# A change to a kernel

A Trainium2 kernel in raw Bass. Each change is traced through the code before it is run; then its result is given, and at the end why.

## The inputs

From the reference program:

~~~python
kernel_name = 'mk_gnn_preln_d1_gnn_r8_ac0864'
_drawn_inputs = setup_inputs
def setup_inputs(seed: int=0):
    np.random.seed(seed)
    _w = jnp.asarray
    def _rec_inputs():
        import jax
        import jax.numpy as jnp
        _gk = jax.random.key(seed)
        x = -0.0005121 + 1.001 * jax.random.normal(jax.random.fold_in(_gk, 1), (12500, 64), jnp.float32)
        src = jax.random.randint(jax.random.fold_in(_gk, 2), (200000,), 0, 12500, jnp.int32)
        dst = jnp.minimum((12500 * jax.random.uniform(jax.random.fold_in(_gk, 3), (200000,)) ** 2.0).astype(jnp.int32), 99999)
        _o = jnp.argsort(dst, stable=True)
        src = src[_o]
        dst = dst[_o]
        return (x, src, dst)
    x, src, dst = _rec_inputs()
    def _L0_gnn_setup():
        import jax, jax.numpy as jnp
        import numpy as np
        N_NODES = 6250
        N_EDGES = 100000
        D_FEAT = 64
        D_HID = 128
        key = jax.random.key(seed)
        k_hid, k_w1, k_w2, k_src, k_dst = jax.random.split(key, 5)
        hid = jax.random.normal(k_hid, (N_NODES, D_FEAT), dtype=jnp.float32)
        W1 = jax.random.normal(k_w1, (2 * D_FEAT, D_HID), dtype=jnp.float32) * (1.0 / np.sqrt(2 * D_FEAT))
        b1 = jnp.zeros((D_HID,), dtype=jnp.float32)
        W2 = jax.random.normal(k_w2, (D_HID, D_FEAT), dtype=jnp.float32) * (1.0 / np.sqrt(D_HID))
        b2 = jnp.zeros((D_FEAT,), dtype=jnp.float32)
        src_idx = jax.random.randint(k_src, (N_EDGES,), 0, N_NODES, dtype=jnp.int64 if jax.config.jax_enable_x64 else jnp.int32)
        dst_idx = jax.random.randint(k_dst, (N_EDGES,), 0, N_NODES, dtype=jnp.int64 if jax.config.jax_enable_x64 else jnp.int32)
        return {'hid': hid, 'W1': W1, 'b1': b1, 'W2': W2, 'b2': b2, 'src_idx': src_idx, 'dst_idx': dst_idx}
    _L0_gnn_all = _L0_gnn_setup()
    _L0_gnn_in = {k: v for k, v in _L0_gnn_all.items() if k in ('W1', 'b1', 'W2', 'b2')}
    del _L0_gnn_all
    return {'x': x, 'src': src, 'dst': dst, 'L0_gnn_W1': _L0_gnn_in['W1'], 'L0_gnn_b1': _L0_gnn_in['b1'], 'L0_gnn_W2': _L0_gnn_in['W2'], 'L0_gnn_b2': _L0_gnn_in['b2']}
def setup_inputs(seed=0):
    import zlib
    import numpy as np
    out = dict(_drawn_inputs(seed))
    spreads = {'L0_gnn_b1': (0.0, 0.1), 'L0_gnn_b2': (0.0, 0.1)}
    factors = {}
    for name, (base, spread) in spreads.items():
        noise = np.random.default_rng([zlib.crc32(name.encode()), seed]).standard_normal(out[name].shape)
        drawn = base * np.exp(spread * noise) if base else spread * noise
        out[name] = jnp.asarray(drawn.astype(out[name].dtype))
    for name, factor in factors.items():
        out[name] = (out[name] * factor).astype(out[name].dtype)
    return out
~~~

## The kernel

This version passes the check below. Parts that the changes do not touch are left out, as marked.

~~~python
from contextlib import ExitStack
import concourse.bass as bass
from concourse import mybir
F32 = mybir.dt.float32
BF16 = mybir.dt.bfloat16
I32 = mybir.dt.int32
ALU = mybir.AluOpType
ACT = mybir.ActivationFunctionType
AX = mybir.AxisListType
NODES, FEAT, HID, EDGES = 12500, 64, 128, 200000
EPS = 1e-5
NP = 125
# ... lines 13 to 15 left out
SPLIT = 112
XT = 20
# ... lines 18 to 41 stand in the diff
    q_table = nc.dram_tensor("q_table", [NODES + WIN, HID], F32).ap()
    ctx = ExitStack()
    with ctx:
        def sb(name, shape, dt=F32):
            return ctx.enter_context(nc.sbuf_tensor(name, shape, dt))
        def sem(name):
            return ctx.enter_context(nc.semaphore(name))
        def sems(names):
            return [sem(n) for n in names.split()]
# ... lines 51 to 61 stand in the diff
        def of_area(rows, at, k, cols, **dims):
            return area[0:rows, at + k * cols:at + (k + 1) * cols].rearrange("p (a b) -> p a b", **dims)
# ... lines 64 to 70 left out
        acc = sb("acc", [128, ACOLS])
        NE = QT * QE
        src_i, dst_i, src_f, dst_f = (acc[:, k * NE:(k + 1) * NE] for k in range(4))
        src_i, dst_i = (a.bitcast(I32).rearrange("p (t e) -> p t e", t=QT) for a in (src_i, dst_i))
        src_f, dst_f = (a.rearrange("p (t e) -> p t e", t=QT) for a in (src_f, dst_f))
        low = sb("low", [128, QT])
        high = sb("high", [128, QT])
        span = sb("span", [128, QT])
        spans_i = sb("spans_i", [1, QT * 128], I32)
        widest = sb("widest", [1, 1], I32)
# ... lines 81 to 116 stand in the diff
        consts, pads, w1_zero, zeroed, w_in, b1_in, w2_in, b2_in, src_in, dst_in, q_pad = sems(
            "consts pads w1_zero zeroed w_in b1_in w2_in b2_in src_in dst_in q_pad")
        dst_cast, src_cast, low_done, base_psum, base_done, windows, dst_psum, src_psum, dst_table, src_table = sems(
            "dst_cast src_cast low_done base_psum base_done windows dst_psum src_psum dst_table src_table")
        x_in = [sem(f"x_in{n}") for n in range(LOADS)]
        total_done, mean_done, centred_done, sq_done, ss_done, std_done, rstd_done, h_done = sems(
            "total_done mean_done centred_done sq_done ss_done std_done rstd_done h_done")
        ht_psum, ht_done, p_psum, q_psum, p_staged, q_staged = sems("ht_psum ht_done p_psum q_psum p_staged q_staged")
        p_out, q_out = ([sem(f"{table}_out{k}") for k in range(STAGES)] for table in "pq")
# ... lines 126 to 159 stand in the diff
            with eng.If(most_nodes < WIN):
                fast()
            with eng.Else():
                general()
# ... lines 164 to 169 left out
        def items(eng, per_quad, per_window, after=None):
            count_items = eng.alloc_register("items")
            eng.reg_mov(count_items, 1)
            eng.wait_ge(windows_counted, 1)
            with eng.Fori(0, QUADS) as n:
                if per_quad:
                    per_quad(n)
                quad_windows = eng.value_load(windows_of[0:1, bass.ds(n, 1)], min_val=0, max_val=MOST)
                with eng.Fori(0, quad_windows) as j:
                    per_window(n, j, eng.snap(count_items))
                    eng.reg_add(count_items, count_items, 1)
                if after:
                    after(n)
# ... lines 183 to 190 stand in the diff
                at = (QT - 1) * 128 * QE
                rows = FULL - (QT - 1) * 128
                sp.dma_start(to[:, 0:QT - 1, :],
# ... lines 194 to 199 stand in the diff
                s = slice(n * XT, (n + 1) * XT)
                sp.dma_start(xs[0:SPLIT, s, :], x_v[0:SPLIT, s, :]).then_inc(x_in[n], 16)
                sp.dma_start(xs[SPLIT:NP, s, :], x_v[SPLIT:NP, s, :]).then_inc(x_in[n], 16)
# ... lines 203 to 209 left out
            for table, staged, stored, first in ((p_v, p_staged, p_out, 0), (q_v, q_staged, q_out, GROUPS)):
                for n in range(GROUPS):
# ... lines 212 to 214 left out
                    sp.dma_start(table[0:SPLIT, s, :], stage[k][0:SPLIT]).then_inc(stored[k], 16)
                    sp.dma_start(table[SPLIT:NP, s, :], stage[k][SPLIT:NP]).then_inc(stored[k], 16)
            for k in range(STAGES):
                sp.wait_ge(q_out[k], q_all_out[k])
# ... lines 219 to 231 stand in the diff
                    at = window_start(sp, low_n, j)
                    sp.wait_ge(item_done, m)
                    sp.dma_start(qw[:, 0, :], q_table[bass.ds(at, WIN), :]).then_inc(w_loaded, 16)
# ... lines 235 to 244 left out
            sp.wait_ge(out_done, 32 * (len(STORES) - 1))
        @block.gpsimd
        def _(pool):
# ... lines 248 to 255 stand in the diff
            nc.gpsimd.affine_select(out=ident[:, :], in_=ident[:, :], compare_op=ALU.not_equal, fill=1.0,
                                    base=0, pattern=[[-1, 128]], channel_multiplier=1).then_inc(consts, 1)
# ... lines 258 to 263 stand in the diff
            nc.gpsimd.iota(shift[:, :], pattern=[[WIN, MOST]], base=0, channel_multiplier=0,
                           allow_small_or_imprecise_dtypes=True).then_inc(consts, 1)
# ... lines 266 to 277 left out
                c = centred[n % CENTRED]
                nc.gpsimd.tensor_tensor(squares[:, n % 2], c, c, ALU.mult).then_inc(sq_done, 1)
# ... lines 280 to 310 stand in the diff
                nc.gpsimd.tensor_tensor(xs[:, s, :], xs[:, s, :], scaled[:, m], ALU.add).then_inc(added_done, 1)
        @block.scalar
        def _(act):
            nc.scalar.preload_act_table(ACT.Sqrt)
            act.dma_start(b1_all[:, :], b1.rearrange("(o h) -> o h", o=1).to_broadcast([NP, HID])).then_inc(b1_in, 16)
            act.wait_ge(w1_zero, 2)
# ... lines 317 to 325 stand in the diff
                                     scale=1.0 / FEAT).then_inc(std_done, 1)
            def ht_of(n):
# ... lines 328 to 344 left out
            for n in range(GROUPS + 2):
                if 1 <= n < GROUPS:
                    root_of(n)
                if 1 <= n <= GROUPS:
# ... lines 349 to 436 stand in the diff
                act.wait_ge(o_psum, b + 1)
                for t in range(BT):
# ... lines 439 to 441 left out
        def _(dve):
# ... lines 443 to 461 left out
            def rel_of(t):
                dve.wait_ge(dst_psum, t + 1)
                w = base[:, 128 * t:128 * (t + 1)].rearrange("e (o q) -> e o q", o=1)
# ... lines 465 to 471 stand in the diff
                dve.wait_ge(dst_cast, 1)
                nc.vector.tensor_reduce(high[:, 0:QT - 1], dst_f[:, 0:QT - 1, :], AX.X, ALU.max)
                nc.vector.scalar_tensor_tensor(real[:, :], dst_f[:, QT - 1, :], float(PAD), dst_f[:, QT - 1, :],
                                               ALU.is_lt, ALU.mult).then_inc(real_done, 1)
            def spans():
                dve.wait_ge(real_done, 1)
# ... lines 478 to 486 stand in the diff
                    sum_squares(n)
# ... lines 488 to 492 left out
                    normalise(n - 1)
# ... lines 494 to 499 stand in the diff
            nc.vector.tensor_reduce(widest[:, :], spans_i[:, 0:QUADS], AX.X, ALU.max).then_inc(widest_done, 1)
            dve.wait_ge(base_done, 1)
            nc.vector.tensor_copy(base_i[:, :], base[0:1, :]).then_inc(windows, 1)
            dve.wait_ge(b1_in, 16)
            for n in range(GROUPS):
# ... lines 505 to 510 left out
                for m, t, w in parts(GT):
                    nc.vector.tensor_tensor(stage[k][:, t:t + w, :],
                                            rows_bank[n % 2][m][0:NP, 0:HID * w].rearrange("p (t h) -> p t h", t=w),
                                            b1_all[:, :].unsqueeze(1).to_broadcast([NP, w, HID]),
# ... lines 515 to 576 stand in the diff
                nc.vector.tensor_scalar(windows_of[:, :], spans_i[:, :], WIN.bit_length() - 1, None,
# ... lines 578 to 585 left out
                def window_general(n, j, m):
                    low_n = dve.value_load(base_i[0:1, bass.ds(n, 1)], min_val=0, max_val=NODES - 1)
                    at = window_start(dve, low_n, j)
                    v, c = acc[:, bass.ds(at, WIN)], count[:, bass.ds(at, WIN)]
# ... lines 590 to 605 stand in the diff
                dve.sem_inc(all_added, 1)
# ... lines 607 to 609 left out
            for b in range(BATCHES):
# ... lines 611 to 613 left out
                for t in range(BT * b, BT * (b + 1)):
                    nc.vector.scalar_tensor_tensor(xs[:, t, :], bank[b % 8][0:NP, 128 * (t % BT):128 * (t % BT) + FEAT],
                                                   inverse[:, t:t + 1], xs[:, t, :],
                                                   ALU.mult, ALU.add).then_inc(res_done, 1)
        @block.tensor
# ... lines 619 to 628 stand in the diff
            def transpose_h(n):
# ... lines 630 to 632 left out
                for i in range(GT // 2):
                    last = nc.tensor.transpose(h_bank[i // 4][:, NP * (i % 4):NP * (i % 4 + 1)],
# ... lines 635 to 667 left out
            for n in range(GROUPS):
# ... lines 669 to 673 left out
                if n < QT:
# ... lines 675 to 678 left out
                    transposed(dst_f, n, bank[n % 2], dst_psum)
# ... lines 680 to 766 stand in the diff
            for b in range(BATCHES):
                if b >= 8:
                    if b - 8 in SHARED:
                        pe.wait_ge(scaled_done, BT * shared(b - 7))
                    else:
# ... lines 772 to 778 stand in the diff
    import numpy as _np
# ... lines 780 to 792 left out
~~~

## The check

Each version is built for the chip and then run in the instruction-level simulator with its race detector on. The run must end, and the outputs must be finite and agree with the reference within bounds. A version can fail by a data race, a semaphore race, a deadlock, NaN or inf, wrong values, a read of memory that it has not written, or a refusal by the build. The simulator fills memory that was never written with NaN and refuses most reads of bytes that still belong to an earlier tile.

## Change 1, to the kernel above

~~~diff
--- before.py
+++ after.py
@@ -18,24 +18,25 @@
 LOADS = NT // XT
 GC = GT * FEAT
 WIN = 128
-QE = 512
+ROWS = 125
+QE = 4 * ROWS
 QUADS = -(-EDGES // QE)
 FULL = EDGES // QE
 REST = EDGES - FULL * QE
-CHUNKS = -(-EDGES // 128)
+CHUNKS = -(-EDGES // ROWS)
 QT = -(-QUADS // 128)
-RING = 12
+RING = 16
+WINDOWS = 8
+FAR = 255.0
 PAD = 65535
 MOST = NODES // WIN + 2
 ACOLS = 12800
-LEAD = 9
-MEMBERS = 4
+MEMBERS = 3
 BT = 4
 BATCHES = NT // BT
 STORES = (0, 6, 12, 18, 23, BATCHES)
 SHARED = tuple(range(1, 22, 2))
 EARLY = 4
-LAG = 4
 CENTRED, HS, STAGES = 4, 3, 3
 def gnn_kernel(nc, x, src, dst, W1, b1, W2, b2, out):
     p_table = nc.dram_tensor("p_table", [NODES, HID], F32).ap()
@@ -51,11 +52,12 @@
         ident = sb("ident", [128, 128])
         ident16 = sb("ident16", [128, 128], BF16)
         columns = sb("columns", [128, WIN])
+        rows_f = sb("rows_f", [128, 1])
         ones16 = sb("ones16", [128, 1], BF16)
         w1 = sb("w1", [128, 2, 2, HID])
         b1_all = sb("b1_all", [NP, HID])
-        w2 = sb("w2", [HID, 128])
-        b2_row = sb("b2_row", [1, 128])
+        w2 = sb("w2", [HID, FEAT])
+        b2_row = sb("b2_row", [1, FEAT])
         xs = sb("xs", [NP, NT, FEAT])
         area = sb("area", [128, ACOLS])
         count = area[0:1, :]
@@ -81,36 +83,30 @@
         shift = sb("shift", [128, MOST])
         base = sb("base", [128, QT * 128])
         base_i = sb("base_i", [1, QT * 128], I32)
-        src_e = sb("src_e", [128, QT * QE], I32)
-        rel_e = sb("rel_e", [128, QT * QE])
-        idx = sb("idx", [128, RING, 4], I32)
+        src_e = sb("src_e", [128, QT * 512], I32)
+        rel_e = sb("rel_e", [128, QT * 512])
+        rel_q = sb("rel_q", [128, QT, QE], BF16)
         g = sb("g", [128, RING, 4 * HID])
-        qw = sb("qw", [WIN, RING, HID])
+        qw = sb("qw", [WIN, WINDOWS, HID])
         rows = g[:, :, :].rearrange("p k c -> p (k c)")
         scaled = rows[0:NP, :].rearrange("p (b t f) -> p b t f", t=BT, f=FEAT)
         centred = [rows[0:NP, k * GC:(k + 1) * GC].rearrange("p (t f) -> p t f", t=GT) for k in range(CENTRED)]
-        windows_of = g[0:1, 1, :].bitcast(I32)
         member = sb("member", [128, MEMBERS, 4, WIN])
+        windows_of = member[0:1, 1, :, :].rearrange("o c w -> o (c w)").bitcast(I32)
         squares = member[0:NP, 0:3, :, :].rearrange("p k c w -> p (k c w)")[:, 0:2 * GC] \
             .rearrange("p (k t f) -> p k t f", k=2, t=GT)
-        member16 = sb("member16", [128, MEMBERS, 4, WIN], BF16)
-        spread = sb("spread", [WIN, 2, 4, 128])
-        z = sb("z", [128, 2, 4 * HID])
-        r = sb("r", [128, 2, 4 * HID])
+        spread = sb("spread", [WIN, 2, 512])
         most, inverse = mean, total
         count_t = b1_all[:, 0:NT]
-        sums_u = w1[:, 0, :, :]
-        sums_c = spans_i.bitcast(F32)[:, :].rearrange("o (k w) -> o k w", w=WIN)
-        zeros = spread[:, 1, 3, :]
-        real = r[:, 0, :]
+        zeros = spread[:, 1, 384:512]
+        real = spread[:, 0, 0:QE]
         bank = [ctx.enter_context(nc.psum_tensor(f"bank{i}", [128, 512], F32)) for i in range(8)]
-        z_bank, u_bank, t_bank = bank[0:2], bank[2:4], [bank[4 + k][:, :].bitcast(BF16) for k in (0, 1)]
-        c_bank = bank[6:8]
+        z_bank, u_bank, row_bank = bank[0:2], bank[2:4], bank[4:6]
         h_bank, rows_bank = bank[0:2], [bank[2:5], bank[5:8]]
-        rows_ready, rows_in, rows_used, w_loaded, m_made, m_copied, m_turned, m_spread, q_spread, z_made, r_made, \
-            u_made, u_moved, c_moved, v_made, v_added, item_done, all_added = sems(
-                "rows_ready rows_in rows_used w_loaded m_made m_copied m_turned m_spread q_spread z_made r_made "
-                "u_made u_moved c_moved v_made v_added item_done all_added")
+        rows_in, rows_used, w_loaded, m_made, m_turned, m_spread, q_spread, z_made, r_made, \
+            u_made, v_added, item_done, all_added = sems(
+                "rows_in rows_used w_loaded m_made m_turned m_spread q_spread z_made r_made "
+                "u_made v_added item_done all_added")
         high_done, real_done, span_done, span_psum, span_done_i, widest_done, windows_shifted, windows_counted = sems(
             "high_done real_done span_done span_psum span_done_i widest_done windows_shifted windows_counted")
         eps_there = sem("eps_there")
@@ -126,34 +122,29 @@
         all_out = [32 * len(range(k, GROUPS, STAGES)) for k in range(STAGES)]
         q_all_out = [32 * len(range((k - GROUPS) % STAGES, GROUPS, STAGES)) for k in range(STAGES)]
         v_zero, count_zero = sems("v_zero count_zero")
-        idx_ready, member_done, member16_done, t_psum, c_psum, spread_done, zq_done, z_done, r_done, u_psum, v_psum, \
-            v_done, c_done, c_copied, u_copied = sems(
-                "idx_ready member_done member16_done t_psum c_psum spread_done zq_done z_done r_done u_psum v_psum "
-                "v_done c_done c_copied u_copied")
+        row_table, member_done, row_done, spread_done, zq_done, z_done, r_done, u_psum, v_done, c_done = sems(
+            "row_table member_done row_done spread_done zq_done z_done r_done u_psum v_done c_done")
         gathered = [sem(f"gathered{k}") for k in range(RING)]
-        window_in = [sem(f"window_in{k}") for k in range(RING)]
-        b2_zero, count_in, most_done, inverse_done, o_psum, scaled_done, added_done, res_done, out_done = sems(
-            "b2_zero count_in most_done inverse_done o_psum scaled_done added_done res_done out_done")
+        window_in = [sem(f"window_in{k}") for k in range(WINDOWS)]
+        count_in, most_done, inverse_done, o_psum, scaled_done, added_done, res_done, out_done = sems(
+            "count_in most_done inverse_done o_psum scaled_done added_done res_done out_done")
         block = ctx.enter_context(nc.Block())
         x_v = x.rearrange("(p t) f -> p t f", t=NT)
         out_v = out.rearrange("(p t) f -> p t f", t=NT)
         p_v = p_table.rearrange("(p t) h -> p t h", t=NT)
         q_v = q_table[0:NODES, :].rearrange("(p t) h -> p t h", t=NT)
         def columns_of(table, t):
-            return table[:, QE * t:QE * (t + 1)].rearrange("e (q c) -> e c q", c=4)
+            return table[0:ROWS, 512 * t:512 * (t + 1)].rearrange("e (q c) -> e c q", c=4)
         def tile_of(b):
-            return b[:, :].rearrange("e (c q) -> e c q", c=4)
+            return b[0:ROWS, :].rearrange("e (c q) -> e c q", c=4)
+        def chunk(of, k, c):
+            return of[:, k, ROWS * c:ROWS * (c + 1)]
+        def ones_and_zeros(k, c):
+            return member[0:ROWS, k, c, :].bitcast(BF16).rearrange("e (w h) -> e w h", h=2)[:, :, 1]
         def parts(rows):
             return [(m, 4 * m, min(4, rows - 4 * m)) for m in range(-(-rows // 4))]
-        def rounds(eng, first, last, step):
-            whole = (last - first) // RING
-            with eng.Fori(0, whole) as i:
-                for j in range(first, first + RING):
-                    step(i * RING + j, j % RING, i + j // RING)
-            for n in range(first + whole * RING, last):
-                step(n, n % RING, n // RING)
         def chunks_of(n):
-            return CHUNKS - 4 * n if isinstance(n, int) and n == QUADS - 1 else 4
+            return CHUNKS - 4 * n if n == QUADS - 1 else 4
         def if_one_window(eng, fast, general):
             eng.wait_ge(widest_done, 1)
             most_nodes = eng.value_load(widest[0:1, 0:1], min_val=0, max_val=NODES - 1)
@@ -183,8 +174,6 @@
             return eng.snap(count_items)
         def shared(b):
             return sum(k < b for k in SHARED)
-        def done(n):
-            return n + (1 + RING)
         @block.sync
         def _(sp):
             def load_edges(what, to, loaded):
@@ -194,6 +183,8 @@
                              what[0:at].rearrange("(t p e) -> p t e", p=128, e=QE)).then_inc(loaded, 16)
                 sp.dma_start(to[0:rows, QT - 1, :],
                              what[at:at + rows * QE].rearrange("(p e) -> p e", e=QE)).then_inc(loaded, 16)
+                if not REST:
+                    return
                 sp.dma_start(to[rows:rows + 1, QT - 1, 0:REST],
                              what[FULL * QE:EDGES].rearrange("(p e) -> p e", p=1)).then_inc(loaded, 16)
             for n in range(LOADS):
@@ -219,13 +210,14 @@
             sp.dma_start(count.rearrange("o (p c) -> o p c", p=128), zeros[:, 0:ACOLS // 128]).then_inc(count_zero, 16)
             sp.wait_ge(q_pad, 16)
             sp.wait_ge(windows, 1)
-            def load_window(n, k, use):
-                sp.wait_ge(zq_done, done(n - RING))
-                at = sp.value_load(base_i[0:1, bass.ds(n, 1)], min_val=0, max_val=NODES - 1)
-                sp.dma_start(qw[:, k, :], q_table[bass.ds(at, WIN), :]).then_inc(window_in[k], 16)
             def fast():
-                rounds(sp, 0, QUADS, load_window)
-                sp.wait_ge(c_done, done(QUADS - 1))
+                for n in range(QUADS):
+                    k = n % WINDOWS
+                    if n >= WINDOWS:
+                        sp.wait_ge(zq_done, n - WINDOWS + 1)
+                    at = sp.value_load(base_i[0:1, n:n + 1], min_val=0, max_val=NODES - 1)
+                    sp.dma_start(qw[:, k, :], q_table[bass.ds(at, WIN), :]).then_inc(window_in[k], 16)
+                sp.wait_ge(c_done, QUADS)
             def general():
                 def load_general(n, j, m):
                     low_n = sp.value_load(base_i[0:1, bass.ds(n, 1)], min_val=0, max_val=NODES - 1)
@@ -248,8 +240,6 @@
             nc.gpsimd.memset(src_i[:, QT - 1, :], 0).then_inc(pads, 1)
             nc.gpsimd.memset(dst_i[:, QT - 1, :], PAD).then_inc(pads, 1)
             nc.gpsimd.memset(w1[:, :, :, :], 0.0).then_inc(w1_zero, 1)
-            nc.gpsimd.memset(w2[:, :], 0.0).then_inc(w1_zero, 1)
-            nc.gpsimd.memset(b2_row[:, :], 0.0).then_inc(b2_zero, 1)
             nc.gpsimd.memset(eps[:, :], EPS).then_inc(eps_there, 1)
             nc.gpsimd.memset(ident[:, :], 0.0).then_inc(consts, 1)
             pool.wait_ge(consts, 1)
@@ -258,6 +248,8 @@
             pool.wait_ge(consts, 2)
             nc.gpsimd.tensor_copy(ident16[:, :], ident[:, :]).then_inc(consts, 1)
             nc.gpsimd.iota(columns[:, :], pattern=[[1, WIN]], base=0, channel_multiplier=0,
+                           allow_small_or_imprecise_dtypes=True).then_inc(consts, 1)
+            nc.gpsimd.iota(rows_f[:, :], pattern=[[0, 1]], base=0, channel_multiplier=1,
                            allow_small_or_imprecise_dtypes=True).then_inc(consts, 1)
             nc.gpsimd.memset(ones16[:, :], 1.0).then_inc(consts, 1)
             nc.gpsimd.memset(zeros[:, :], 0.0).then_inc(zeroed, 1)
@@ -280,31 +272,33 @@
             for n in range(GROUPS):
                 centre(n)
                 square(n)
-            for k in range(1, STAGES):
+            for k in range(STAGES):
                 pool.wait_ge(p_out[k], all_out[k])
-            def gather(n, k, use):
-                ready = pool.to_reg(n + 1)
-                pool.wait_ge(p_out[0], all_out[0])
-                pool.wait_ge(idx_ready, ready)
+            pool.wait_ge(src_table, QT)
+            def gather(n):
+                k = n % RING
+                if n >= RING:
+                    pool.wait_ge(u_psum, n - RING + 1)
                 for j in range(chunks_of(n)):
                     nc.gpsimd.indirect_dma_start(
-                        out=g[:, k, j * HID:(j + 1) * HID], out_offset=None, in_=p_table,
-                        in_offset=bass.IndirectOffsetOnAxis(ap=idx[:, k, j:j + 1], axis=0)).then_inc(gathered[k], 16)
+                        out=g[0:ROWS, k, j * HID:(j + 1) * HID], out_offset=None, in_=p_table,
+                        in_offset=bass.IndirectOffsetOnAxis(ap=src_e[0:ROWS, 4 * n + j:4 * n + j + 1], axis=0))\
+                        .then_inc(gathered[k], 16)
+            def fast():
+                for n in range(RING, QUADS):
+                    gather(n)
             def general():
                 first_rows_in(pool)
-                def gather_general(n):
-                    ready = pool.to_reg(n + 1)
-                    pool.wait_ge(p_out[0], all_out[0])
-                    pool.wait_ge(rows_ready, ready)
+                for n in range(QUADS):
+                    pool.wait_ge(rows_used, n + 1)
                     for j in range(4):
                         nc.gpsimd.indirect_dma_start(
-                            out=g[:, 0, j * HID:(j + 1) * HID], out_offset=None, in_=p_table,
-                            in_offset=bass.IndirectOffsetOnAxis(ap=idx[:, 0, j:j + 1], axis=0)).then_inc(rows_in, 16)
-                with pool.Fori(0, QUADS) as n:
-                    gather_general(n)
+                            out=g[0:ROWS, 0, j * HID:(j + 1) * HID], out_offset=None, in_=p_table,
+                            in_offset=bass.IndirectOffsetOnAxis(ap=src_e[0:ROWS, 4 * n + j:4 * n + j + 1], axis=0))\
+                            .then_inc(rows_in, 16)
             for n in range(RING):
-                gather(n, n, 0)
-            if_one_window(pool, lambda: rounds(pool, RING, QUADS, gather), general)
+                gather(n)
+            if_one_window(pool, fast, general)
             for m, b in enumerate(SHARED):
                 s = slice(BT * b, BT * (b + 1))
                 pool.wait_ge(scaled_done, BT * (m + 1))
@@ -317,9 +311,8 @@
             for half in (0, 1):
                 act.dma_start(w1[FEAT * half:FEAT * (half + 1), half, :, :],
                               W1.rearrange("(a f) h -> f a h", a=2)).then_inc(w_in, 16)
-            act.dma_start(w2[:, 0:FEAT], W2).then_inc(w2_in, 16)
-            act.wait_ge(b2_zero, 1)
-            act.dma_start(b2_row[:, 0:FEAT], b2.rearrange("(o f) -> o f", o=1)).then_inc(b2_in, 16)
+            act.dma_start(w2[:, :], W2).then_inc(w2_in, 16)
+            act.dma_start(b2_row[:, :], b2.rearrange("(o f) -> o f", o=1)).then_inc(b2_in, 16)
             def root_of(n):
                 act.wait_ge(ss_done, n + 1)
                 nc.scalar.activation(stats[:, n % 2, 1, :], stats[:, n % 2, 0, :], ACT.Sqrt, bias=eps[:, :],
@@ -349,88 +342,26 @@
                     ht_of(n - 1)
                 if n >= 2:
                     p_of(n - 2)
-            act.wait_ge(src_table, QT)
-            for n in range(RING):
-                nc.scalar.copy(idx[:, n, :], src_e[:, n * 4:n * 4 + 4]).then_inc(idx_ready, 1)
             act.wait_ge(base_psum, 1)
             nc.scalar.copy(base[:, :], bank[0][:, :]).then_inc(base_done, 1)
             act.wait_ge(dst_table, QT)
             act.wait_ge(zeroed, 1)
+            act.wait_ge(row_table, QT)
             nc.scalar.copy(acc[:, :], zeros[:, 0:1].to_broadcast([128, ACOLS])).then_inc(v_zero, 1)
-            for credit in (member16_done, spread_done, r_done, c_copied, u_copied):
-                act.sem_inc(credit, RING)
-            def indices_of(n, k):
-                act.wait_ge(z_done, done(n - RING))
-                nc.scalar.copy(idx[:, k, :], src_e[:, bass.ds(n * 4, 4)]).then_inc(idx_ready, 1)
-            def spread_of(n, k, use):
-                act.wait_ge(t_psum, done(n))
-                act.wait_ge(zq_done, done(n - 2))
-                w = 128 * chunks_of(n)
-                nc.scalar.copy(spread[:, k % 2, :, :].rearrange("p c e -> p (c e)")[:, 0:w],
-                               t_bank[k % 2][:, 0:w]).then_inc(spread_done, 1)
-            def copy_counts(n, k, use):
-                act.wait_ge(c_psum, done(n))
-                act.wait_ge(v_psum, done(n - 4))
-                act.wait_ge(c_done, done(n - 4))
-                nc.scalar.copy(sums_c[:, k % 4, :], c_bank[k % 2][0:1, 0:WIN]).then_inc(c_copied, 1)
-            def copy_sums(n, k, use):
-                act.wait_ge(u_psum, done(n))
-                act.wait_ge(v_psum, done(n - 2))
-                nc.scalar.copy(sums_u[:, k % 2, :], u_bank[k % 2][:, 0:WIN]).then_inc(u_copied, 1)
-            def relu(n, k, use):
-                w = HID * chunks_of(n)
-                act.wait_ge(z_done, done(n))
-                act.wait_ge(u_psum, done(n - 2))
-                nc.scalar.activation(r[:, k % 2, 0:w], z[:, k % 2, 0:w], ACT.Relu).then_inc(r_done, 1)
-            def member16_of(n, k, use):
-                act.wait_ge(member_done, done(n))
-                act.wait_ge(u_psum, done(n - MEMBERS))
-                c = chunks_of(n)
-                nc.scalar.copy(member16[:, k % MEMBERS, 0:c, :],
-                               member[:, k % MEMBERS, 0:c, :]).then_inc(member16_done, 1)
-            def quads(n, k, use):
-                here = isinstance(n, int)
-                if not here or RING <= n + LEAD < QUADS:
-                    indices_of(n + LEAD, (k + LEAD) % RING)
-                if here and n == 2:
-                    act.wait_ge(q_pad, 16)
-                    act.wait_ge(count_zero, 16)
-                if not here or 1 <= n <= QUADS:
-                    spread_of(n - 1, (k - 1) % RING, 0)
-                if here and n == 1:
-                    act.wait_ge(span_done_i, 1)
-                    act.wait_ge(widest_done, 1)
-                if not here or 1 <= n <= QUADS:
-                    copy_counts(n - 1, (k - 1) % RING, 0)
-                if not here or 3 <= n <= QUADS + 2:
-                    copy_sums(n - 3, (k - 3) % RING, 0)
-                if not here or 2 <= n <= QUADS + 1:
-                    relu(n - 2, (k - 2) % RING, 0)
-                if not here or n < QUADS:
-                    member16_of(n, k, 0)
             def fast():
-                for n in range(LAG):
-                    quads(n, n, 0)
-                rounds(act, LAG, QUADS - LEAD, quads)
-                for n in range(QUADS - LEAD, QUADS + LAG):
-                    quads(n, n % RING, n // RING)
+                for n in range(QUADS):
+                    w = HID * chunks_of(n)
+                    act.wait_ge(z_done, n + 1)
+                    nc.scalar.activation(g[0:ROWS, n % RING, 0:w], g[0:ROWS, n % RING, 0:w], ACT.Relu)\
+                        .then_inc(r_done, 1)
             def general():
                 first_rows_in(act)
-                def indices_general(n):
-                    act.wait_ge(rows_used, n + 1)
-                    nc.scalar.copy(idx[:, 0, :], src_e[:, bass.ds(n * 4, 4)]).then_inc(rows_ready, 1)
                 def window_general(n, j, m):
-                    act.wait_ge(m_made, m)
-                    nc.scalar.copy(member16[:, 0, :, :], member[:, 0, :, :]).then_inc(m_copied, 1)
                     act.wait_ge(m_turned, m)
-                    nc.scalar.copy(spread[:, 0, :, :].rearrange("p c e -> p (c e)"), t_bank[0][:, 0:512])\
-                        .then_inc(m_spread, 1)
+                    nc.scalar.copy(spread[:, 0, 0:QE], row_bank[0][:, 0:QE]).then_inc(m_spread, 1)
                     act.wait_ge(z_made, m)
-                    nc.scalar.activation(r[:, 0, :], z[:, 0, :], ACT.Relu).then_inc(r_made, 1)
-                    act.wait_ge(u_made, m)
-                    nc.scalar.copy(sums_u[:, 0, :], u_bank[0][:, 0:WIN]).then_inc(u_moved, 1)
-                    nc.scalar.copy(sums_c[:, 0, :], c_bank[0][0:1, 0:WIN]).then_inc(c_moved, 1)
-                items(act, indices_general, window_general)
+                    nc.scalar.activation(g[0:ROWS, 2, :], g[0:ROWS, 1, :], ACT.Relu).then_inc(r_made, 1)
+                items(act, None, window_general)
             if_one_window(act, fast, general)
             act.wait_ge(inverse_done, 1)
             for m, b in enumerate(SHARED):
@@ -465,7 +396,7 @@
                 nc.vector.tensor_tensor(columns_of(rel_e, t), tile_of(bank[t % 2]), w.to_broadcast([128, 4, 128]),
                                         ALU.subtract).then_inc(dst_table, 1)
             def smallest():
-                dve.wait_ge(dst_in, 48)
+                dve.wait_ge(dst_in, 48 if REST else 32)
                 nc.vector.tensor_copy(dst_f, dst_i).then_inc(dst_cast, 1)
                 nc.vector.tensor_reduce(low[:, :], dst_i, AX.X, ALU.min).then_inc(low_done, 1)
             def largest():
@@ -478,9 +409,14 @@
                 nc.vector.tensor_reduce(high[:, QT - 1:QT], real[:, :], AX.X, ALU.max).then_inc(high_done, 1)
                 dve.wait_ge(high_done, 1)
                 nc.vector.tensor_tensor(span[:, :], high[:, :], low[:, :], ALU.subtract).then_inc(span_done, 1)
+            def rows_of():
+                dve.wait_ge(low_done, 1)
+                for t in range(QT):
+                    nc.vector.tensor_scalar(rel_q[:, t, :], dst_f[:, t, :], low[:, t:t + 1], FAR,
+                                            ALU.subtract, ALU.min).then_inc(row_table, 1)
             mean_of(0)
             mean_of(1)
-            dve.wait_ge(src_in, 48)
+            dve.wait_ge(src_in, 48 if REST else 32)
             nc.vector.tensor_copy(src_f, src_i).then_inc(src_cast, 1)
             for n in range(GROUPS + 1):
                 if n < GROUPS:
@@ -494,6 +430,7 @@
             smallest()
             largest()
             spans()
+            rows_of()
             dve.wait_ge(span_psum, 1)
             nc.vector.tensor_copy(spans_i[:, :], bank[1][0:1, :]).then_inc(span_done_i, 1)
             dve.wait_ge(span_done_i, 1)
@@ -515,62 +452,56 @@
                                             ALU.add).then_inc(q_staged, 1)
                 if n < QT:
                     rel_of(n)
-            for credit in (member_done, z_done, v_done, c_done):
-                dve.sem_inc(credit, RING)
-            def members_of(n, k, use):
-                dve.wait_ge(u_psum, done(n - MEMBERS))
-                dve.wait_ge(member16_done, done(n - MEMBERS))
-                for j in range(chunks_of(n)):
-                    last = nc.vector.tensor_scalar(member[:, k % MEMBERS, j, :], columns[:, :],
-                                                   rel_e[:, bass.ds(n * 4 + j, 1)], None, ALU.is_equal)
-                last.then_inc(member_done, 1)
-            def add_rows(n, k, use):
+            def spread_of(n):
+                w = ROWS * chunks_of(n)
+                dve.wait_ge(row_done, n + 1)
+                if n >= 2:
+                    dve.wait_ge(zq_done, n - 1)
+                nc.vector.tensor_scalar(spread[:, n % 2, 0:w], row_bank[n % 2][:, 0:w], rows_f[:, :], None,
+                                        ALU.is_equal).then_inc(spread_done, 1)
+            def members_of(n):
+                if n >= MEMBERS:
+                    dve.wait_ge(u_psum, n - MEMBERS + 1)
+                nc.vector.tensor_tensor(member[0:ROWS, n % MEMBERS, :, :],
+                                        columns[0:ROWS, :].unsqueeze(1).to_broadcast([ROWS, 4, WIN]),
+                                        rel_e[0:ROWS, 4 * n:4 * n + 4].unsqueeze(2).to_broadcast([ROWS, 4, WIN]),
+                                        ALU.is_equal).then_inc(member_done, 1)
+            def add_rows(n):
                 w = HID * chunks_of(n)
-                dve.wait_ge(zq_done, done(n))
-                dve.wait_ge(gathered[k], use * 64 + 16 * chunks_of(n))
-                dve.wait_ge(r_done, done(n - 2))
-                nc.vector.tensor_tensor(z[:, k % 2, 0:w], z_bank[k % 2][:, 0:w], g[:, k, 0:w],
-                                        ALU.add).then_inc(z_done, 1)
-            def window_of(n, of):
-                at = dve.value_load(base_i[0:1, bass.ds(n, 1)], min_val=0, max_val=NODES - 1)
-                return of[:, bass.ds(at, WIN)]
-            def add_counts(n, k, use):
-                c = window_of(n, count)
-                dve.wait_ge(c_copied, done(n))
-                dve.wait_ge(c_done, done(n - 1))
-                nc.vector.tensor_tensor(c, c, sums_c[:, k % 4, :], ALU.add).then_inc(c_done, 1)
-            def add_products(n, k, use):
-                v = window_of(n, acc)
-                dve.wait_ge(v_psum, done(n))
-                dve.wait_ge(v_done, done(n - 1))
-                nc.vector.tensor_tensor(v, v, u_bank[k % 2][:, 2 * WIN:3 * WIN], ALU.add).then_inc(v_done, 1)
+                rows_n = g[0:ROWS, n % RING, 0:w]
+                dve.wait_ge(zq_done, n + 1)
+                dve.wait_ge(gathered[n % RING], n // RING * 64 + 16 * chunks_of(n))
+                nc.vector.tensor_tensor(rows_n, z_bank[n % 2][0:ROWS, 0:w], rows_n, ALU.add).then_inc(z_done, 1)
+            def add_sums(n):
+                at = dve.value_load(base_i[0:1, n:n + 1], min_val=0, max_val=NODES - 1)
+                v, c = acc[:, bass.ds(at, WIN)], count[:, bass.ds(at, WIN)]
+                dve.wait_ge(u_psum, n + 1)
+                if n:
+                    dve.wait_ge(v_done, n)
+                nc.vector.tensor_tensor(v, v, u_bank[n % 2][:, 0:WIN], ALU.add).then_inc(v_done, 1)
+                if n:
+                    dve.wait_ge(c_done, n)
+                nc.vector.tensor_tensor(c, c, u_bank[n % 2][0:1, WIN:2 * WIN], ALU.add).then_inc(c_done, 1)
             def scales():
                 dve.wait_ge(count_in, 16)
                 nc.vector.tensor_scalar(most[:, :], count_t[:, :], 1.0, None, ALU.max).then_inc(most_done, 1)
                 dve.wait_ge(most_done, 1)
                 nc.vector.reciprocal(inverse[:, :], most[:, :]).then_inc(inverse_done, 1)
-            def quads(n, k, use):
-                here = isinstance(n, int)
-                if not here or n < QUADS:
-                    members_of(n, k, 0)
-                if here and n == 1:
-                    dve.wait_ge(count_zero, 16)
-                if not here or 1 <= n <= QUADS:
-                    add_counts(n - 1, (k - 1) % RING, 0)
-                if not here or 2 <= n <= QUADS + 1:
-                    add_rows(n - 2, (k - 2) % RING, use - (1 if k < 2 else 0))
-                if here and n == QUADS + 1:
-                    scales()
-                if here and n == 4:
-                    dve.wait_ge(v_zero, 1)
-                if not here or n >= 4:
-                    add_products(n - 4, (k - 4) % RING, 0)
             def fast():
-                for n in range(LAG):
-                    quads(n, n, 0)
-                rounds(dve, LAG, QUADS - LEAD, quads)
-                for n in range(QUADS - LEAD, QUADS + LAG):
-                    quads(n, n % RING, n // RING)
+                dve.wait_ge(count_zero, 16)
+                dve.wait_ge(v_zero, 1)
+                spread_of(0)
+                members_of(0)
+                for n in range(QUADS + 2):
+                    if n + 1 < QUADS:
+                        spread_of(n + 1)
+                    if n < QUADS:
+                        add_rows(n)
+                    if n + 1 < QUADS:
+                        members_of(n + 1)
+                    if n >= 2:
+                        add_sums(n - 2)
+                scales()
             def general():
                 first_rows_in(dve)
                 dve.wait_ge(span_done_i, 1)
@@ -590,16 +521,18 @@
                     gathers = dve.to_reg((n + 1) * 64)
                     dve.wait_ge(item_done, m)
                     for k in range(4):
-                        last = nc.vector.tensor_scalar(member[:, 0, k, :], columns[:, :], shift[:, bass.ds(j, 1)],
-                                                       rel_e[:, bass.ds(n * 4 + k, 1)], ALU.add, ALU.is_equal)
+                        last = nc.vector.tensor_scalar(member[0:ROWS, 0, k, :], columns[0:ROWS, :],
+                                                       shift[0:ROWS, bass.ds(j, 1)],
+                                                       rel_e[0:ROWS, bass.ds(n * 4 + k, 1)], ALU.add, ALU.is_equal)
                     last.then_inc(m_made, 1)
                     dve.wait_ge(q_spread, m)
                     dve.wait_ge(rows_in, gathers)
-                    nc.vector.tensor_tensor(z[:, 0, :], z_bank[0][:, :], g[:, 0, :], ALU.add).then_inc(z_made, 1)
-                    dve.wait_ge(v_made, m)
-                    nc.vector.tensor_tensor(v, v, u_bank[0][:, 2 * WIN:3 * WIN], ALU.add).then_inc(v_added, 1)
+                    nc.vector.tensor_tensor(g[0:ROWS, 1, :], z_bank[0][0:ROWS, :], g[0:ROWS, 0, :],
+                                            ALU.add).then_inc(z_made, 1)
+                    dve.wait_ge(u_made, m)
+                    nc.vector.tensor_tensor(v, v, u_bank[0][:, 0:WIN], ALU.add).then_inc(v_added, 1)
                     dve.wait_ge(v_added, m)
-                    nc.vector.tensor_tensor(c, c, sums_c[:, 0, :], ALU.add).then_inc(item_done, 1)
+                    nc.vector.tensor_tensor(c, c, u_bank[0][0:1, WIN:2 * WIN], ALU.add).then_inc(item_done, 1)
                 def quad_done(n):
                     dve.sem_inc(rows_used, 1)
                 dve.wait_ge(item_done, items(dve, None, window_general, quad_done))
@@ -619,10 +552,10 @@
         def _(pe):
             def transposed(table, t, to, psum):
                 for c in range(4):
-                    last = nc.tensor.transpose(to[:, 128 * c:128 * (c + 1)], table[:, t, 128 * c:128 * (c + 1)],
+                    last = nc.tensor.transpose(to[0:ROWS, 128 * c:128 * (c + 1)], table[:, t, ROWS * c:ROWS * (c + 1)],
                                                ident[:, :])
                 last.then_inc(psum, 1)
-            pe.wait_ge(consts, 5)
+            pe.wait_ge(consts, 6)
             pe.wait_ge(src_cast, 1)
             for t in range(QT):
                 transposed(src_f, t, bank[2 + t], src_psum)
@@ -680,87 +613,63 @@
             pe.wait_ge(w2_in, 16)
             pe.wait_ge(b2_in, 16)
             pe.wait_ge(q_staged, 3 * GROUPS)
-            for credit in (t_psum, c_psum, zq_done, u_psum, v_psum):
-                pe.sem_inc(credit, RING)
-            def spread_q(n, k, use):
-                pe.wait_ge(spread_done, done(n))
-                pe.wait_ge(window_in[k], use * 16 + 16)
-                pe.wait_ge(z_done, done(n - 2))
-                for j in range(chunks_of(n)):
-                    last = nc.tensor.matmul(z_bank[k % 2][:, HID * j:HID * (j + 1)], spread[:, k % 2, j, :],
-                                            qw[:, k, :], start=True, stop=True)
+            pe.wait_ge(row_table, QT)
+            def broadcast_rows(n):
+                w = ROWS * chunks_of(n)
+                if n >= 2:
+                    pe.wait_ge(spread_done, n - 1)
+                nc.tensor.matmul(row_bank[n % 2][:, 0:w], ident16[:, n % 128:n % 128 + 1].to_broadcast([128, 128]),
+                                 rel_q[:, n // 128, 0:w], start=True, stop=True).then_inc(row_done, 1)
+            def spread_q(n):
+                pe.wait_ge(spread_done, n + 1)
+                pe.wait_ge(window_in[n % WINDOWS], 16 * (n // WINDOWS + 1))
+                if n >= 2:
+                    pe.wait_ge(z_done, n - 1)
+                for c in range(chunks_of(n)):
+                    last = nc.tensor.matmul(z_bank[n % 2][0:ROWS, HID * c:HID * (c + 1)], chunk(spread, n % 2, c),
+                                            qw[:, n % WINDOWS, :], start=True, stop=True)
                 last.then_inc(zq_done, 1)
-            def sum_edges(n, k, use):
-                pe.wait_ge(r_done, done(n))
-                pe.wait_ge(v_done, done(n - 2))
-                sums = u_bank[k % 2]
-                chunks = chunks_of(n)
+            def sum_rows(to, rows_n, k, chunks):
                 for c in range(chunks):
-                    last = nc.tensor.matmul(sums[:, 0:WIN], r[:, k % 2, HID * c:HID * (c + 1)],
-                                            member[:, k % MEMBERS, c, :], start=c == 0, stop=c == chunks - 1)
-                last.then_inc(u_psum, 1)
-            def transpose_members(n, k, use):
-                pe.wait_ge(member16_done, done(n))
-                pe.wait_ge(spread_done, done(n - 2))
-                for c in range(chunks_of(n)):
-                    last = nc.tensor.transpose(t_bank[k % 2][:, 128 * c:128 * (c + 1)], member16[:, k % MEMBERS, c, :],
-                                               ident16[:, :])
-                last.then_inc(t_psum, 1)
-                pe.wait_ge(c_copied, done(n - 2))
-                for c in range(chunks_of(n)):
-                    last = nc.tensor.matmul(c_bank[k % 2][0:1, 0:WIN], ones16[:, :], member16[:, k % MEMBERS, c, :],
-                                            start=c == 0, stop=c == chunks_of(n) - 1)
-                last.then_inc(c_psum, 1)
-            def to_v(k, of_sums, of_counts):
-                nc.tensor.matmul(u_bank[k][:, 2 * WIN:3 * WIN], w2[:, :], of_sums, start=True, stop=False)
-                return nc.tensor.matmul(u_bank[k][:, 2 * WIN:3 * WIN], b2_row[:, :], of_counts, start=False, stop=True)
-            def add_to_v(n, k, use):
-                pe.wait_ge(u_copied, done(n))
-                pe.wait_ge(c_copied, done(n))
-                to_v(k % 2, sums_u[:, k % 2, :], sums_c[:, k % 4, :]).then_inc(v_psum, 1)
-            def quads(n, k, use):
-                here = isinstance(n, int)
-                if not here or 1 <= n <= QUADS:
-                    spread_q(n - 1, (k - 1) % RING, use - (0 if k else 1))
-                if not here or 2 <= n <= QUADS + 1:
-                    sum_edges(n - 2, (k - 2) % RING, 0)
-                if not here or n < QUADS:
-                    transpose_members(n, k, 0)
-                if not here or 3 <= n <= QUADS + 2:
-                    add_to_v(n - 3, (k - 3) % RING, 0)
+                    nc.tensor.matmul(to[0:1, WIN:2 * WIN], ones16[0:ROWS, :], ones_and_zeros(k, c),
+                                     start=c == 0, stop=c == chunks - 1)
+                for c in range(chunks):
+                    last = nc.tensor.matmul(to[:, 0:WIN], rows_n[:, HID * c:HID * (c + 1)], member[0:ROWS, k, c, :],
+                                            start=c == 0, stop=c == chunks - 1)
+                return last
+            def sum_edges(n):
+                pe.wait_ge(member_done, n + 1)
+                pe.wait_ge(r_done, n + 1)
+                if n >= 2:
+                    pe.wait_ge(c_done, n - 1)
+                sum_rows(u_bank[n % 2], g[0:ROWS, n % RING, :], n % MEMBERS, chunks_of(n)).then_inc(u_psum, 1)
             def fast():
-                for n in range(LAG):
-                    quads(n, n, 0)
-                rounds(pe, LAG, QUADS - LEAD, quads)
-                for n in range(QUADS - LEAD, QUADS + LAG):
-                    quads(n, n % RING, n // RING)
-                pe.wait_ge(v_done, done(QUADS - 1))
-                pe.wait_ge(c_done, done(QUADS - 1))
+                broadcast_rows(0)
+                for n in range(QUADS + 1):
+                    if n + 1 < QUADS:
+                        broadcast_rows(n + 1)
+                    if n < QUADS:
+                        spread_q(n)
+                    if n >= 1:
+                        sum_edges(n - 1)
+                pe.wait_ge(v_done, QUADS)
+                pe.wait_ge(c_done, QUADS)
             def general():
                 def window_general(n, j, m):
                     loads = pe.to_reg(m * 16)
-                    pe.wait_ge(m_copied, m)
+                    pe.wait_ge(m_made, m)
                     for c in range(4):
-                        last = nc.tensor.transpose(t_bank[0][:, 128 * c:128 * (c + 1)], member16[:, 0, c, :],
-                                                   ident16[:, :])
+                        last = nc.tensor.transpose(row_bank[0][:, ROWS * c:ROWS * (c + 1)], member[0:ROWS, 0, c, :],
+                                                   ident[0:ROWS, 0:ROWS])
                     last.then_inc(m_turned, 1)
                     pe.wait_ge(m_spread, m)
                     pe.wait_ge(w_loaded, loads)
                     for c in range(4):
-                        last = nc.tensor.matmul(z_bank[0][:, HID * c:HID * (c + 1)], spread[:, 0, c, :], qw[:, 0, :],
-                                                start=True, stop=True)
+                        last = nc.tensor.matmul(z_bank[0][0:ROWS, HID * c:HID * (c + 1)], chunk(spread, 0, c),
+                                                qw[:, 0, :], start=True, stop=True)
                     last.then_inc(q_spread, 1)
                     pe.wait_ge(r_made, m)
-                    for c in range(4):
-                        nc.tensor.matmul(u_bank[0][:, 0:WIN], r[:, 0, HID * c:HID * (c + 1)], member[:, 0, c, :],
-                                         start=c == 0, stop=c == 3)
-                    for c in range(4):
-                        last = nc.tensor.matmul(c_bank[0][0:1, 0:WIN], ones16[:, :], member16[:, 0, c, :],
-                                                start=c == 0, stop=c == 3)
-                    last.then_inc(u_made, 1)
-                    pe.wait_ge(u_moved, m)
-                    pe.wait_ge(c_moved, m)
-                    to_v(0, sums_u[:, 0, :], sums_c[:, 0, :]).then_inc(v_made, 1)
+                    sum_rows(u_bank[0], g[0:ROWS, 2, :], 0, 4).then_inc(u_made, 1)
                 items(pe, None, window_general)
                 pe.wait_ge(all_added, 1)
             if_one_window(pe, fast, general)
@@ -772,7 +681,9 @@
                         pe.wait_ge(res_done, BT * (b - 7 - shared(b - 7)))
                 for t in range(BT):
                     node = slice(BT * b + t, BT * b + t + (NP - 1) * NT + 1, NT)
-                    last = nc.tensor.transpose(bank[b % 8][0:NP, 128 * t:128 * (t + 1)], acc[:, node], ident[:, :])
+                    to = bank[b % 8][0:NP, 128 * t:128 * t + FEAT]
+                    nc.tensor.matmul(to, acc[:, node], w2[:, :], start=True, stop=False)
+                    last = nc.tensor.matmul(to, count[:, node], b2_row[:, :], start=False, stop=True)
                 last.then_inc(o_psum, 1)
 _INS = ["x", "src", "dst", "L0_gnn_W1", "L0_gnn_b1", "L0_gnn_W2", "L0_gnn_b2"]
 def kernel(**inputs):
~~~

### Trace

1. Hunks, in order.
 - Constants: `ROWS = 125`, `QE` 512→500, `RING` 12→16, `WINDOWS = 8`, `MEMBERS` 4→3.
 - Buffers: `rows_f` and `rel_q` are new. `w2` and `b2_row` shrink to 64 columns. `z`, `r`, `idx` and `member16` go. `zeros`, `real` and `windows_of` get new homes. `row_bank` is banks 4 and 5.
 - Semaphores: `row_table` and `row_done` come in, and about twenty go, `b2_zero` among them.
 - Helpers: `columns_of` and `tile_of` are cut to 125 partitions; `chunk` and `ones_and_zeros` are new.
 - Sync: `if not REST: return`; unrolled window loads.
 - Pool: memsets of `w2` and `b2_row` removed; `rows_f` iota added; gathers index from `src_e`.
 - Scalar: `w2` and `b2_row` loads changed; its fast loop is now a relu only.
 - Vector: `rows_of`, `spread_of`, `members_of`, `add_rows`, `add_sums`.
 - Tensor: `broadcast_rows`, `sum_rows`, and W2 applied at the end.

2. Sizes. 200000/500 gives `QUADS` = 400, `FULL` = 400, `REST` = 0, `CHUNKS` = 1600, `QT` = 4. The last tile has 400 - 384 = 16 rows, and each of the two load DMAs adds 16. The waits become `48 if REST else 32`, that is 32, so the counts agree. `NE` = 2000 and 4 × 2000 = 8000 fits `ACOLS` = 12800.

3. SBUF per partition: `g` +8192, `rel_q` +4000, `qw` -2048, `member` -2048, `member16` -4096, `z` and `r` -8192. The total falls, so space is no concern.

4. Pool constants. `consts` is incremented by the ident memset, `affine_select`, the `ident16` copy, the `columns` iota, the `rows_f` iota and the `ones16` memset: 6. The wait became `pe.wait_ge(consts, 6)`, which agrees.

5. Removed memsets. Question: which waits counted them? `nc.gpsimd.memset(w2[:, :], 0.0).then_inc(w1_zero, 1)` is gone. What remains printed is `nc.gpsimd.memset(w1[:, :, :, :], 0.0).then_inc(w1_zero, 1)`, one increment. The scalar queue still has `act.wait_ge(w1_zero, 2)`, directly after the `b1_all` DMA. That line is number 316 of the old file. The scalar hunk starts at old line 317 and the Pool hunk before it ends at old line 310; both are offset by six lines, so nothing between them changed. In the passing version the two memsets made exactly 2. Now the value stops at 1.

6. Following that wait. ACT issues the table preload and the `b1_all` DMA, then stops at `w1_zero >= 2`. Behind it on the same queue stand the two `W1` loads (`w_in`), the `w2` and `b2_row` loads, and every `root_of`, so `std_done` never moves. PE reaches `pe.wait_ge(w2_in, 16)`, which cannot be met either. No printed line adds a second increment. Lines 258 to 277 of Pool are partly left out, but the old total of 2 is fully explained by the two printed memsets. `b2_zero` was removed together with its wait, so that one closes; `w1_zero` does not.

7. `rel_of`. Output `columns_of(rel_e, t)` and input `tile_of(bank[t % 2])` are now [125, 4, 128], while `w.to_broadcast([128, 4, 128])` keeps 128 partitions. The Trainium skill's SBUF page says an instruction carries a single active-channel count, so the operands disagree. Whether the builder rejects this or takes 125 from the output cannot be read from the printed lines. It is a second serious suspicion, possibly met at build.

8. `zeros`. It is now `spread[:, 1, 384:512]`. `spread_of(1)` writes columns 0 to 499 of slot 1. `fast` waits `count_zero` and `v_zero`, which cover the count DMA and the ACT fill. The old ACT code also waited `q_pad` just before its write of slot 1; now only SP waits it. `broadcast_rows(1)` comes before `spread_q(0)` on PE, so `window_in` does not order it either. The line issuing the pad DMA is left out, so its source is unproved. This remains a possible race.

9. Main loop, cycle check. First trip: PE does `broadcast_rows(0)`, `broadcast_rows(1)`, then `spread_q(0)` on `spread_done >= 1`; DVE does `spread_of(0)`, `members_of(0)`, `spread_of(1)` (`row_done >= 2`), `add_rows(0)` (`zq_done >= 1`). Trip 20: `broadcast_rows(21)` needs `spread_done` 20; `spread_of(21)` needs `zq_done` 20, from `spread_q(19)`; `sum_edges(19)` needs `c_done` 18, from `add_sums(17)` in DVE trip 19. Last trip: PE trip 400 does `sum_edges(399)`, and DVE trip 401 does `add_sums(399)`. No cycle arises here.

10. Rings. `gather(16)` waits `u_psum >= 1`, so the `g` slot 0 has been read by `sum_edges(0)`. `load` of window 8 waits `zq_done >= 1`. `members_of(3)` waits `u_psum >= 1`. The gather wait for n = 16 is 64 + 64 = 128, matching eight DMAs. These reuses are covered.

11. PSUM accumulation. `sum_rows` finishes the count group in columns 128 to 255 before the value group's start clears the bank's bits. The PSUM page of the Trainium skill says only bits are cleared, not data, so the counts survive. At the end each t closes its two-matmul group before the next starts, and `acc[:, node]` against `w2` gives [125, 64], with `count[:, node]` against `b2_row` adding the bias.

12. Values. The f32 pattern of 1.0 has 0x3F80 in its high half, which is bf16 1.0, so `[:, :, 1]` of the bitcast is right. `rel_q` is capped at 255, exact in bf16. With 125-row chunks the last quad is whole.

13. Weighing. The semaphore shortfall in step 5 holds on every schedule and stops the scalar queue near its start, ahead of any main-loop access. The possible `q_pad` race lies beyond it and is not reached. Only a build refusal over `rel_of`'s 128-partition operand could come earlier, and that depends on an unshown builder check. The forecast is that the kernel hangs.

Verdict before the run: it deadlocks (chance of passing: 3 in 100).

### Result

The version was refused by the build.

~~~text
AssertionError: tensor_tensor partition size mismatch: AP[0] has 125 partitions, AP[2] has 128 partitions
  line 701, in kernel: gnn_kernel(nc, *args, out)
  line 372, in gnn_kernel: @block.vector
  line 454, in _: rel_of(n)
  line 396, in rel_of: nc.vector.tensor_tensor(columns_of(rel_e, t), tile_of(bank[t % 2]), w.to_broadcast([128, 4, 128]),
~~~

## Trying a fix

Step 7 named this fault: in `rel_of`, AP[0], `columns_of(rel_e, t)`, has 125 partitions, and AP[2], the broadcast `w`, has 128. Cut `w` and its broadcast to `ROWS`. Step 5's shortfall follows behind it: `w1_zero` stops at 1, so ACT has to wait for 1.

~~~diff
--- before.py
+++ after.py
@@ -308,5 +308,5 @@
             nc.scalar.preload_act_table(ACT.Sqrt)
             act.dma_start(b1_all[:, :], b1.rearrange("(o h) -> o h", o=1).to_broadcast([NP, HID])).then_inc(b1_in, 16)
-            act.wait_ge(w1_zero, 2)
+            act.wait_ge(w1_zero, 1)
             for half in (0, 1):
                 act.dma_start(w1[FEAT * half:FEAT * (half + 1), half, :, :],
@@ -393,6 +393,6 @@
             def rel_of(t):
                 dve.wait_ge(dst_psum, t + 1)
-                w = base[:, 128 * t:128 * (t + 1)].rearrange("e (o q) -> e o q", o=1)
-                nc.vector.tensor_tensor(columns_of(rel_e, t), tile_of(bank[t % 2]), w.to_broadcast([128, 4, 128]),
+                w = base[0:ROWS, 128 * t:128 * (t + 1)].rearrange("e (o q) -> e o q", o=1)
+                nc.vector.tensor_tensor(columns_of(rel_e, t), tile_of(bank[t % 2]), w.to_broadcast([ROWS, 4, 128]),
                                         ALU.subtract).then_inc(dst_table, 1)
             def smallest():
~~~

All three operands of `rel_of` now cover partitions 0 to 124, the only ones of `rel_e` that the main loop reads. The one remaining `w1_zero` increment meets the wait and still orders the `w1` memset before its loads; `w2` and `b2_row` need no memset now. Space is unchanged. The main risk is the dropped ACT wait for `q_pad` before slot 1 of `spread`, which holds `zeros`, is overwritten; left-out lines may hide another fault. Chance of passing: 66 in 100.

The patched version passed the check.

The run confirms that equal partition counts let the build finish and that nothing else stops this version; it was not run on a chip. The patch cures the fault and keeps the 125-row chunks, giving up nothing of the change. The `w1_zero` hunk was not run alone, so the hang it is meant to prevent is not proven. The printed code shows no further place to mend, and the pass does not show what orders the `q_pad` copy.

## Why change 1 failed

The deciding rule is the build's own: the operands of one `tensor_tensor` must have the same partition count. The Trainium skill's SBUF page agrees, since an instruction carries one count of active channels. Before the change `columns_of` and `tile_of` took every partition, as the broadcast does, so the line was legal.

For the second fault, a wait for at least a count ends only if the increments reach it. Two printed memsets supplied them for `w1_zero` before the change; no run tested this alone.

On a chip. The build refuses this version, so no program exists and nothing reaches a chip.

The trace in hindsight. Step 7 found the mismatch with the right shapes but left open whether the builder would reject it. Step 13 then set it aside as something that "depends on an unshown builder check", and forecast a hang. Step 7 had itself cited the single active-channel count, and no printed line supported "takes 125 from the output". A build refusal precedes any semaphore wait, so it ranked above step 5.

Steps 5 and 6 name a likely second fault from printed lines. It was never run by itself; the patched version waits for 1 and passed. Step 6's "PE reaches `pe.wait_ge(w2_in, 16)`" is not supported: that wait stands after the `for n in range(GROUPS)` loop, and with `std_done` stopped PE would be held before that loop, at a wait that is left out.

Step 1's "about twenty" removed semaphores is too many: 13 names go, and `window_in` shrinks from 12 to 8. Step 1 also says that `zeros` gets a new home, but `spread[:, 1, 3, :]` and `spread[:, 1, 384:512]` are the same bytes; only `real` and `windows_of` move. Step 4's count of 6 leaves out the printed `shift` iota, which also increments `consts`: the total is 7, and the wait for 6 covers the six instructions before it.

Step 8 rightly left its doubt about `q_pad` open. The patched version does not restore the scalar wait and passed the race check, but the lines that issue the pad DMA are left out, so what orders it stays unseen.

To carry over. When a change narrows the partition range of helper views, compare dim 0 of every operand in each elementwise instruction, such as `tensor_tensor`, that uses them, including hard-coded broadcasts such as `to_broadcast([128, 4, 128])`. Rank a mismatch there as a build refusal, ahead of any hang.
